# Mamba selective scan block followed by a normalised gated feed-forward layer

A Trainium2 kernel in raw Bass, and a series of changes to it. Each change is traced through the code, then its result is given.

The sequence is cut into chunks of 512 tokens, two per batch row, and every engine but the sync queue runs each `step` over 16 state units, each split into zones; `AT` places most of the non-scan jobs at (unit, zone) positions. The tensor engine projects, transposes and sums the states in PSUM, the scalar engine forms the log term of softplus, the decays and the copies out of PSUM, and the vector engine runs `tensor_tensor_scan`. GpSimd multiplies by the B and C rows for the states assigned to it, and the sync queue moves inputs, broadcast rows and results. In one step the scan of chunk c overlaps the preparation of chunk c + 1, the first norm and the gate and up products of chunk c - 1, and the down projection and second norm of chunk c - 2. Buffers are reused by parity or slot, and explicit semaphores counted per chunk and unit order the engines.

## The inputs

The reference program's inputs, by name, type and shape:

~~~text
L0_attn_x: float32 [16, 1024, 256]
L0_attn_W_xproj: float32 [96, 256]
L0_attn_W_dt: float32 [256, 64]
L0_attn_b_dt: float32 [256]
L0_attn_A_log: float32 [256, 16]
L0_attn_Dp: float32 [256]
L0_ffn_w_gate: int32 [768, 256]
L0_ffn_w_up: int32 [768, 256]
L0_ffn_w_down: int32 [256, 768]
~~~

## The kernel

This version passes the check below. Parts that the changes do not touch are left out, as marked.

~~~python
from contextlib import ExitStack
import concourse.bass as bass
from concourse import mybir
P = 128
F32 = mybir.dt.float32
BF16 = mybir.dt.bfloat16
F16 = mybir.dt.float16
I32 = mybir.dt.int32
ALU = mybir.AluOpType
ACT = mybir.ActivationFunctionType
T = 512
EPS = 1e-5
QUANT = 127.0
X1_SCALE = 2.0 ** 11
POOL_STATES = (0, 1, 2, 3, 4, 5, 6, 7, 9, 10, 11, 13, 14)
UB_AHEAD = 3
C_LAG = 1
CARRY_LAG = 0
CARRY_ZONE = 2
POOL_LAG = 1
SUM_LAG = {True: 3, False: 2}
AT = {
    "weights": (7, 1), "x_transposed": (0, 3), "x_out": (0, 0), "project": (1, 4), "rank_out": (2, 2),
    "bc_out": (2, 0), "project_dt": (4, 0), "softplus_abs": (5, 1), "softplus_exp": (5, 2),
    "softplus_log": (5, 3), "dt_of": (7, 2), "u_of": (10, 0), "u_transposed0": (12, 0), "u_out0": (13, 3),
    "u_transposed1": (14, 3), "u_out1": (14, 1), "z_out": (2, 2), "stats1": (3, 2), "mean1": (4, 2),
    "norm_log": (5, 1), "norm_exp": (5, 2), "shifts": (6, 1), "norm1_0": (5, 3), "norm1_1": (6, 0),
    "norm1_2": (6, 1), "norm1_3": (6, 3), "x1_transposed": (8, 2), "x1_high": (8, 1), "x1_low": (8, 2),
    "gate0": (9, 3), "gate1": (9, 3), "gate2": (10, 1), "gate3": (10, 1), "gate4": (10, 2), "gate5": (10, 2),
    "silu0": (9, 0), "silu1": (9, 0), "silu2": (9, 2), "silu3": (9, 2), "silu4": (10, 0), "silu5": (10, 0),
    "exp_table": (10, 0), "up0": (10, 2), "up1": (10, 2), "up2": (11, 1), "up3": (11, 3), "up4": (12, 2),
    "up5": (13, 4), "hidden0": (11, 0), "hidden1": (11, 0), "hidden2": (12, 0), "hidden3": (13, 0),
    "hidden4": (14, 2), "hidden5": (15, 0), "skip0": (8, 0), "skip1": (7, 2), "down0": (0, 2), "down1": (1, 0),
    "down2": (1, 2), "down3": (1, 2), "down4": (3, 1), "down5": (3, 1), "down6": (3, 1), "down7": (3, 2),
    "residual0": (2, 1), "residual1": (4, 2), "stats2": (5, 0), "mean2": (5, 1), "norm2_0": (9, 1),
    "norm2_1": (13, 3), "norm2_2": (15, 1), "norm2_3": (15, 1), "bc_turned": (9, 2), "bc_cols": (9, 3),
}
K_STATES = (3, 6, 7, 10, 13, 14, 15)
K_AHEAD = 2
K_SLOTS = 2
LATE = 12
STORE_AT = 10
DA_LEAD = {3: 2, 6: 3, 7: 3, 10: 3, 13: 2, 14: 2}
UB_SLOTS = 3
H_SLOTS = 8
def mamba_ffn_block(nc, x, w_xproj, w_dt, b_dt, a_log, d_skip, w_gate, w_up, w_down, out):
    BATCH, SEQ, D = x.shape
    N = a_log.shape[1]
    R = w_dt.shape[1]
    HID = w_gate.shape[0]
    DH = D // P
    NH = HID // P
    TT = T // P
    CHUNKS = BATCH * SEQ // T
    BC = 2 * N
    assert DH == 2 and SEQ == 2 * T and CHUNKS >= 4 and N == 16 and NH == 6 and R == 64 and R + 2 * BC == P
    NP = len(POOL_STATES)
    ND = N - NP
    DVE_STATES = [s for s in range(N) if s not in POOL_STATES]
    NK = len(K_STATES)
    B_STATES = [s for s in range(N) if s not in K_STATES]
    NB = N - NK
    B_RUNS = [[s for s in B_STATES if sum(k < s for k in K_STATES) == r] for r in range(NK + 1)]
    B_RUNS = [run for run in B_RUNS if run]
    RUN_OF = {s: r for r, run in enumerate(B_RUNS) for s in run}
    NR = len(B_RUNS)
# ... lines 67 to 72 left out
    SUM_ORDER = sorted(range(N), key=lambda s: (sum_at[s], s))
# ... lines 74 to 77 left out
    with ExitStack() as ctx:
        def sb(name, shape, dt):
            return ctx.enter_context(nc.sbuf_tensor(name, shape, dt))
        def ps(name, shape):
            return ctx.enter_context(nc.psum_tensor(name, shape, F32))
        def sem(name):
            return ctx.enter_context(nc.semaphore(name))
        ident = sb("ident", [P, P], F32)
        neg_a = sb("neg_a", [P, DH, N], F32)
        a_raw = sb("a_raw", [P, DH, N], F32)
        skip_raw = sb("skip_raw", [P, DH], F32)
        skip1 = sb("skip1", [P, DH], F32)
        skip_diag = sb("skip_diag", [P, DH, P], F32)
        w_xproj_rows = sb("w_xproj_rows", [R + BC, D], F32)
        w_dt_rows = sb("w_dt_rows", [P, DH, R], F32)
        wt_proj = sb("wt_proj", [P, DH, R + BC], F32)
        wt_dt = sb("wt_dt", [R + 1, DH, P], F32)
        wt_gate = sb("wt_gate", [P, DH, HID], F16)
        wt_up = sb("wt_up", [P, DH, HID], F16)
# ... lines 97 to 100 left out
        ROWS = slice(R, R + BC)
# ... lines 102 to 127 left out
        bc_dram = nc.dram_tensor("bc_rows_dram", (2, BC, T), F32, kind="Internal").ap()
# ... lines 129 to 147 left out
        s_wfloat = sem("s_wfloat")
        s_wt_ps = sem("s_wt_ps")
        s_wt = sem("s_wt")
        s_a_exp = sem("s_a_exp")
        s_neg_a = sem("s_neg_a")
        s_skip1 = sem("s_skip1")
        s_skip_diag = sem("s_skip_diag")
        s_xt_ps = sem("s_xt_ps")
        s_xt = sem("s_xt")
        s_proj_ps = sem("s_proj_ps")
        s_bt_ps = sem("s_bt_ps")
        s_rank = sem("s_rank")
        s_bt = sem("s_bt")
        s_dt_ps = sem("s_dt_ps")
        s_sp_abs = sem("s_sp_abs")
        s_sp_exp = sem("s_sp_exp")
        s_sp_log = sem("s_sp_log")
        s_dt = sem("s_dt")
        s_u = sem("s_u")
        s_rows = sem("s_rows")
        s_rows_dram = sem("s_rows_dram")
        s_b = [sem(f"s_b{r}") for r in range(NR)]
        s_ut_ps = sem("s_ut_ps")
        s_ut = sem("s_ut")
# ... lines 172 to 201 left out
        block = ctx.enter_context(nc.Block())
        def wait(eng, s, value):
            if value > 0:
                eng.wait_ge(s, value)
        waited = {}
        def first_wait(eng, s, value):
            first = value > waited.get((eng, s.name), 0)
            if first:
                waited[eng, s.name] = value
            return first
        def units(c, s):
            return N * c + (s + 1)
        def wait_hc(eng, c, s):
            if s in POOL_STATES:
                wait(eng, s_hc_pool, NP * c + (POOL_STATES.index(s) + 1))
            else:
                wait(eng, s_hc_dve, ND * c + (sum(q not in POOL_STATES for q in range(s)) + 1))
        C_WRAPPED = sum(s + C_LAG >= N for s in DVE_STATES)
        def c_after_norm(s):
            return (s + C_LAG) % N > AT["norm_exp"][0]
        def k_units(c, s):
            return NK * c + (K_STATES.index(s) + 1)
        def ub_slot(c, i):
            return (NB * c + i) % UB_SLOTS
        def k_slot(c, i):
            return (NK * c + i) % K_SLOTS
# ... lines 228 to 233 left out
        def unit_at(c, s, k, par):
            if s + k < 0:
                return c - 1, s + k + N, 1 - par
            if s + k >= N:
                return c + 1, s + k - N, 1 - par
            return c, s + k, par
        def sums(c, s):
            return N * c + (SUM_ORDER.index(s) + 1)
        def over_chunks(eng, step, tail):
# ... lines 243 to 248 left out
            tail(CHUNKS - 1)
        def due_at(s, zone):
            return lambda job: AT[job] == (s, zone)
        SMALL_LOADS = 4
        WEIGHT_BATCHES = 2 * DH + 2
        @block.sync
        def _(sp):
# ... lines 256 to 269 left out
            for q in range(DH):
                sp.dma_start(w_rows[2 + q].bitcast(I32), w_down[q * P:(q + 1) * P, :]).then_inc(s_w_in, 16)
            wait(sp, s_xt_ps, 1)
            sp.dma_start(x_in[:, :, :], x_chunks[1]).then_inc(s_x_in, 16)
            def store(c):
                sp.wait_ge(s_out_ready, TT * (c + 2))
                sp.dma_start(out_chunks[c],
                             res_n[:, :, :]).then_inc(s_out, 16)
            def load(c):
                wait(sp, s_xt_ps, c)
                sp.dma_start(x_in[:, :, :],
                             x_chunks[c]).then_inc(s_x_in, 16)
            def rows_out(c, par):
                sp.wait_ge(s_rows, c + 1)
                sp.dma_start(bc_dram[par], bc_rows[ROWS, :]).then_inc(s_rows_dram, 16)
                sp.wait_ge(s_rows_dram, 16 * (c + 1))
            def broadcast_b(c, r, par):
                first, last = B_RUNS[r][0], B_RUNS[r][-1]
                i, n = B_STATES.index(first), last + 1 - first
                if c > 0:
                    wait(sp, s_ub, NB * (c - 1) + i + n)
                sp.dma_start(b_bc[:, i:i + n, :], bc_dram[par:par + 1, first:last + 1, :].broadcast_to(
                    [P, n, T])).then_inc(s_b[r], 16)
            def broadcast_c(c, s, par):
                i = POOL_STATES.index(s)
                if c > 0:
                    wait(sp, s_hc_pool, NP * (c - 1) + i + 1)
                sp.dma_start(c_bc[:, i:i + 1, :],
                             bc_dram[par:par + 1, N + s:N + s + 1, :].broadcast_to(
# ... lines 299 to 301 left out
            def broadcasts(c, par, first, last):
                for unit, kind, which in sorted(freed):
                    if first <= unit < last:
                        (broadcast_c if kind else broadcast_b)(c, which, par)
            rows_out(0, 0)
            broadcasts(0, 0, -N, LATE)
            def step(c, par, batch, nxt, core, prev, last):
                if core:
                    broadcasts(c, par, LATE, 2 * N)
                if nxt and c + 2 < CHUNKS:
                    load(c + 2)
                if nxt:
                    rows_out(c + 1, 1 - par)
                    broadcasts(c + 1, 1 - par, -N, STORE_AT)
                if last:
                    store(c - 2)
                if nxt:
                    broadcasts(c + 1, 1 - par, STORE_AT, LATE)
# ... lines 320 to 326 left out
            sp.wait_ge(s_out, 16 * (CHUNKS + 2))
        @block.gpsimd
        def _(pool):
            nc.gpsimd.memset(ident[:, :], 0.0).then_inc(s_fill, 1)
            pool.wait_ge(s_fill, 1)
            nc.gpsimd.affine_select(out=ident[:, :], in_=ident[:, :], compare_op=ALU.not_equal, fill=1.0,
                                    base=0, pattern=[[-1, P]], channel_multiplier=1).then_inc(s_const, 1)
            def u_of(c, par):
                if first_wait(pool, s_dt, c + 1):
                    pool.wait_ge(s_dt, c + 1)
                nc.gpsimd.tensor_tensor(u[:, par, :, :], dt[:, par, :, :], x_t[:, par, :, :],
                                        ALU.mult).then_inc(s_u, 1)
            def times_b(c, s, par):
                i = B_STATES.index(s)
                if first_wait(pool, s_u, c + 1):
                    pool.wait_ge(s_u, c + 1)
                if first_wait(pool, s_b[RUN_OF[s]], 16 * (c + 1)):
                    pool.wait_ge(s_b[RUN_OF[s]], 16 * (c + 1))
                slot_freed(pool, B_STATES, c, i, UB_SLOTS)
                nc.gpsimd.tensor_tensor(ub[:, ub_slot(c, i), :, :], u[:, par, :, :],
                                        b_bc[:, i:i + 1, :].broadcast_to([P, DH, T]),
                                        ALU.mult).then_inc(s_ub, 2 if c == 0 and i == 1 else 1)
            def times_c(c, s, par, batch):
                i = POOL_STATES.index(s)
                if par == 0:
                    pool.wait_ge(s_carry, units(batch, s))
                elif first_wait(pool, s_scan, 2 * units(c, s)):
                    pool.wait_ge(s_scan, 2 * units(c, s))
                pool.wait_ge(s_c[i], 16 * (c + 1))
                nc.gpsimd.tensor_tensor(h[:, s % H_SLOTS, :, :], h[:, s % H_SLOTS, :, :],
                                        c_bc[:, i:i + 1, :].broadcast_to([P, DH, T]),
                                        ALU.mult).then_inc(s_hc_pool, 1)
            for s in range(1, UB_AHEAD):
                if s in B_STATES:
                    times_b(0, s, 0)
            def step(c, par, batch, nxt, core, prev, last):
                for s in range(N):
                    ca, sa, pa = unit_at(c, s, UB_AHEAD, par)
                    for zone in range(2):
                        due = due_at(s, zone)
                        if nxt and due("u_of"):
                            u_of(c + 1, 1 - par)
                        if zone == 0:
                            if core and (sa >= UB_AHEAD or nxt) and sa in B_STATES:
                                times_b(ca, sa, pa)
                        elif core and s - POOL_LAG in POOL_STATES:
                            times_c(c, s - POOL_LAG, par, batch)
            def tail(c):
                pass
            over_chunks(pool, step, tail)
        @block.scalar
        def _(act):
            nc.scalar.preload_act_table_set("natural_log_exp_and_others")
            act.wait_ge(s_xt_ps, 1)
            nc.scalar.copy(x_t[:, 0, :, :], p_m[:, :, :]).then_inc(s_xt, 1)
            act.wait_ge(s_wt_ps, 1)
            w_proj_t = p_y[:, 0, 0:DH * (R + BC)].rearrange("p (q r) -> p q r", q=DH)
            nc.scalar.copy(wt_proj[:, :, :], w_proj_t).then_inc(s_wt, 1)
            nc.scalar.copy(wt_dt[0:R, :, :], p_y[0:R, 1, 0:DH * P].rearrange(
                "p (q r) -> p q r", q=DH)).then_inc(s_wt, 1)
            ffn_weights = ([wt_gate[:, q, :] for q in range(DH)] + [wt_up[:, q, :] for q in range(DH)]
                           + [wt_down[:, 3 * q:3 * q + 3, :].rearrange("p j d -> p (j d)") for q in range(2)])
            def weights_out(n):
                act.wait_ge(s_wt_ps, n + 2)
                nc.scalar.copy(ffn_weights[n], p_m_flat[:, 0:HID]).then_inc(s_wt, 1)
            def x_out(c, par):
                act.wait_ge(s_xt_ps, c + 1)
                nc.scalar.copy(x_t[:, par, :, :], p_m[:, :, :]).then_inc(s_xt, 1)
            def rank_out(c):
                act.wait_ge(s_proj_ps, c + 1)
                nc.scalar.copy(rank_t[0:R, :], p_m[0:R, 0, :]).then_inc(s_rank, 1)
            def bc_out(c):
                act.wait_ge(s_proj_ps, c + 1)
                if first_wait(act, s_rows_dram, 16 * c):
                    act.wait_ge(s_rows_dram, 16 * c)
                wait(act, s_ones, 4)
                if first_wait(act, s_bt_ps, c):
                    act.wait_ge(s_bt_ps, c)
                nc.scalar.copy(bc_rows[ROWS, :], p_m[ROWS, 0, :]).then_inc(s_rows, 1)
            def bc_cols(c, par):
                act.wait_ge(s_bt_ps, c + 1)
                if first_wait(act, s_c_ps, ND * (c - 1)):
                    act.wait_ge(s_c_ps, ND * (c - 1))
                if first_wait(act, s_ubt, TT * NK * (c - 1)):
                    act.wait_ge(s_ubt, TT * NK * (c - 1))
                nc.scalar.copy(bc_t[:, par, :, :], p_bc[:, :, ROWS]).then_inc(s_bt, 1)
            def softplus_abs(c, par):
                act.wait_ge(s_dt_ps, c + 1)
                nc.scalar.activation(dt[:, par, :, :], p_m[:, :, :], ACT.Abs).then_inc(s_sp_abs, 1)
            def softplus_exp(c, par):
                act.wait_ge(s_sp_abs, c + 1)
                nc.scalar.activation(dt[:, par, :, :], dt[:, par, :, :], ACT.Exp, scale=-1.0).then_inc(s_sp_exp, 1)
            def softplus_log(c, par):
                act.wait_ge(s_sp_exp, c + 1)
                nc.scalar.activation(dt[:, par, :, :], dt[:, par, :, :], ACT.Ln, bias=1.0).then_inc(s_sp_log, 1)
            def carry(c, s):
                if first_wait(act, s_scan, 2 * units(c, s)):
                    act.wait_ge(s_scan, 2 * units(c, s))
                nc.scalar.copy(h_carry[:, s, :], h[:, s % H_SLOTS, :, T - 1]).then_inc(s_carry, 1)
            def decay(c, s, par, q):
                if first_wait(act, s_dt, c + 1):
                    act.wait_ge(s_dt, c + 1)
                if s in K_STATES:
                    i = K_STATES.index(s)
                    slot_freed(act, K_STATES, c, i, K_SLOTS)
                    da, done = da_k[:, k_slot(c, i), q, :], s_da_k[q]
                else:
                    if first_wait(act, s_scan, 2 * units(c, s) - 2 + q - 1):
                        act.wait_ge(s_scan, 2 * units(c, s) - 2 + q - 1)
                    da, done = p_da[:, q, :], s_da
                nc.scalar.activation(da, dt[:, par, q, :], ACT.Exp, scale=neg_a[:, q, s:s + 1]).then_inc(done, 1)
            def u_out(c, a):
                act.wait_ge(s_ut_ps, 2 * c + a + 1)
                if first_wait(act, s_ubt, TT * NK * c):
                    act.wait_ge(s_ubt, TT * NK * c)
                nc.scalar.copy(u_t[:, 2 * a:2 * a + 2, :], p_o[:, :, :]).then_inc(s_ut, 1)
            def times_b(c, s, par, half):
                i = K_STATES.index(s)
                if half == 0:
                    if first_wait(act, s_bt, c + 1):
                        act.wait_ge(s_bt, c + 1)
                    if first_wait(act, s_ut, 2 * (c + 1)):
                        act.wait_ge(s_ut, 2 * (c + 1))
                    if first_wait(act, s_ub_ps, DH * (k_units(c, s) - K_SLOTS)):
                        act.wait_ge(s_ub_ps, DH * (k_units(c, s) - K_SLOTS))
                for k in range(2 * half, 2 * half + 2):
                    nc.scalar.activation(ub_t[:, k_slot(c, i), k, :], u_t[:, k, :], ACT.Identity,
                                         scale=bc_t[:, par, k, s:s + 1]).then_inc(s_ubt, 1)
            def z_out(c):
                act.wait_ge(s_y, N * (c + 1))
                nc.scalar.copy(z[:, :, :], p_y_tok).then_inc(s_z, 1)
            def norm1(c, k, x1=x1):
                if first_wait(act, s_ln, c + 1):
# ... lines 460 to 463 left out
                nc.scalar.activation(x1[:, k, :], z[:, k, :], ACT.Identity, bias=shift[:, 0, k:k + 1],
                                     scale=rstd[:, 0, k:k + 1]).then_inc(s_x1, 1)
            def x1_high(c):
                act.wait_ge(s_x1t_ps, c + 1)
                nc.scalar.mul(x1_t[:, 0, :, :], p_m[:, :, :], X1_SCALE).then_inc(s_x1_hi, 1)
            def silu(c, j, bank=None, hid=hid):
                act.wait_ge(s_gate_ps, NH * c + (j + 1))
                nc.scalar.activation(hid[:, j, :], p_m[:, j % 2, :] if bank is None else bank, ACT.Silu,
                                     scale=1.0 / (QUANT * X1_SCALE)).then_inc(s_silu, 1)
            def exp_table():
                nc.scalar.preload_act_table_set("natural_log_exp_and_others")
            def norm_log(call, c1, c2, k=slice(0, 2), tiles=slice(0, TT)):
                wait(act, s_mean[0], c1)
                wait(act, s_mean[1], c2)
                nc.scalar.activation(log_var[:, k, tiles], mean_var[:, k, tiles, 1], ACT.Ln,
                                     bias=eps[:, :]).then_inc(s_log_var, 1)
            def norm_exp(call, k=slice(0, 2), tiles=slice(0, TT)):
                act.wait_ge(s_log_var, call)
                if call < CHUNKS:
# ... lines 483 to 507 left out
            act.wait_ge(s_skip1, 1)
            for q in range(DH):
                decay(0, 0, 0, q)
            bc_cols(0, 0)
            for a in range(2):
                u_out(0, a)
            act.wait_ge(s_const, 1)
            for q in range(DH):
                nc.scalar.mul(skip_diag[:, q, :], ident[:, :], skip1[:, q:q + 1]).then_inc(s_skip_diag, 1)
            def step(c, par, batch, nxt, core, prev, last):
                for s in range(N):
                    for zone in range(4):
                        due = due_at(s, zone)
                        if prev and due("z_out"):
                            z_out(c - 1)
                        if nxt and due("x_out"):
                            x_out(c + 1, 1 - par)
                        if nxt and due("rank_out"):
                            rank_out(c + 1)
                        if nxt and due("bc_out"):
                            bc_out(c + 1)
                        if nxt and due("bc_cols"):
                            bc_cols(c + 1, 1 - par)
                        for a in range(2):
                            if nxt and due(f"u_out{a}"):
                                u_out(c + 1, a)
                        if nxt and due("softplus_abs"):
                            softplus_abs(c + 1, 1 - par)
                        if nxt and due("softplus_exp"):
                            softplus_exp(c + 1, 1 - par)
                        if nxt and due("softplus_log"):
                            softplus_log(c + 1, 1 - par)
                        if (prev or last) and due("norm_log"):
                            norm_log(c, c if prev else 0, c - 1 if last else 0)
                        if (prev or last) and due("norm_exp"):
                            norm_exp(c)
                        for k in range(TT):
                            if prev and due(f"norm1_{k}"):
                                norm1(c - 1, k)
                        if prev and due("x1_high"):
                            x1_high(c - 1)
                        for j in range(NH):
                            if prev and due(f"silu{j}"):
                                silu(c - 1, j)
                        if prev and due("exp_table"):
                            exp_table()
                        for k in range(TT):
                            if last and due(f"norm2_{k}"):
                                norm2(c - 2, c, k)
                        if nxt and not prev and zone == 0 and s - AT["weights"][0] - 1 in range(WEIGHT_BATCHES):
                            weights_out(s - AT["weights"][0] - 1)
                        if zone % 2 == 0:
                            ck, sk, pk = unit_at(c, s, K_AHEAD, par)
                            if core and (sk >= K_AHEAD or nxt) and sk in K_STATES:
                                times_b(ck, sk, pk, zone // 2)
                        else:
                            for ahead in sorted({1, *DA_LEAD.values()}):
                                ce, se, pe_ = unit_at(c, s, ahead, par)
                                if DA_LEAD.get(se, 1) == ahead and core and (se >= ahead or nxt):
                                    decay(ce, se, pe_, zone // 2)
                        if zone == CARRY_ZONE:
                            cq, sq, pq = unit_at(c, s, -CARRY_LAG, par)
                            if pq == 0 and (core if s >= CARRY_LAG else prev):
                                carry(cq, sq)
# ... lines 572 to 592 left out
        def _(dve):
            nc.vector.memset(rank_t[R:R + 1, :], 1.0).then_inc(s_ones, 1)
            nc.vector.memset(mean_var[:, 1, :, :], 1.0).then_inc(s_ones, 1)
            nc.vector.memset(eps[:, :], EPS).then_inc(s_ones, 1)
            nc.vector.memset(bc_rows[:, :], 0.0).then_inc(s_ones, 1)
            dve.wait_ge(s_a_exp, 1)
            nc.vector.tensor_scalar_mul(neg_a[:, :, :], neg_a[:, :, :], -1.0).then_inc(s_neg_a, 1)
            nc.vector.tensor_scalar_add(skip1[:, :], skip_raw[:, :], 1.0).then_inc(s_skip1, 1)
            def weights_to_float():
                dve.wait_ge(s_w_in, 16 * len(w_rows))
                for rows in w_rows:
                    nc.vector.tensor_copy(rows, rows.bitcast(I32)).then_inc(s_wfloat, 1)
            def dt_of(c, par):
                dve.wait_ge(s_sp_log, c + 1)
                nc.vector.scalar_tensor_tensor(dt[:, par, :, :], p_m[:, :, :], 0.0, dt[:, par, :, :],
                                               ALU.max, ALU.add).then_inc(s_dt, 1)
            def scan(c, s, par, batch, q):
                if s in K_STATES:
                    dve.wait_ge(s_ub_ps, DH * (k_units(c, s) - 1) + q + 1)
                    dve.wait_ge(s_da_k[q], k_units(c, s))
                    da, dbx = da_k[:, k_slot(c, K_STATES.index(s)), q, :], p_da[:, q, :]
                else:
                    i = B_STATES.index(s)
                    dve.wait_ge(s_da, DH * (NB * c + i) + q + 1)
                    if c == 0 and s == 0:
                        dve.wait_ge(s_ub_first, 1)
                    elif q == 0:
                        dve.wait_ge(s_ub, NB * c + (i + 1))
                    da, dbx = p_da[:, q, :], ub[:, ub_slot(c, i), q, :]
                if q == 0:
                    ch, sh, _ = unit_at(c, s, -H_SLOTS, par)
                    if ch >= 0:
                        if first_wait(dve, s_y, sums(ch, sh)):
                            dve.wait_ge(s_y, sums(ch, sh))
                if par == 0:
                    initial = 0.0
                else:
                    initial = h_carry[:, s, q:q + 1]
                    if q == 0:
                        dve.wait_ge(s_carry, units(batch, s))
                nc.vector.tensor_tensor_scan(h[:, s % H_SLOTS, q, :], da, dbx, initial, ALU.mult, ALU.add).then_inc(s_scan, 1)
            def times_c(c, s, par, batch):
                i = DVE_STATES.index(s)
# ... lines 636 to 640 left out
                nc.vector.tensor_tensor(h[:, s % H_SLOTS, :, :], h[:, s % H_SLOTS, :, :],
                                        p_c[:, :, :].broadcast_to([P, DH, T]),
                                        ALU.mult).then_inc(s_hc_dve, 1)
            def norm_stats(k, src, tiles=range(TT)):
                for t in tiles:
                    nc.vector.bn_stats(stats[:, k, t, :], src[:, t, :]).then_inc(s_stats[k], 1)
            def norm_mean(k, tiles=range(TT)):
                for t in tiles:
                    ins = nc.vector.bn_aggr(mean_var[:, k, t, :], stats[:, k, t, :])
                ins.then_inc(s_mean[k], 1)
            def shifts(call, k=slice(0, 2), tiles=slice(0, TT)):
                dve.wait_ge(s_rstd, call)
                nc.vector.scalar_tensor_tensor(shift[:, k, tiles], mean_var[:, k, tiles, 0], -1.0,
                                               p_rstd[:, k, tiles], ALU.mult, ALU.mult).then_inc(s_ln, 1)
            def x1_low(c):
                dve.wait_ge(s_x1_hi, c + 1)
                nc.vector.scalar_tensor_tensor(x1_t[:, 1, :, :], p_m[:, :, :], X1_SCALE, x1_t[:, 0, :, :],
                                               ALU.mult, ALU.subtract).then_inc(s_x1_lo, 1)
            def hidden(c, j, bank=None, hid=hid):
                dve.wait_ge(s_up_ps, NH * c + (j + 1))
                nc.vector.scalar_tensor_tensor(hid[:, j, :], p_m[:, j % 2, :] if bank is None else bank,
                                               1.0 / (QUANT * X1_SCALE), hid[:, j, :],
                                               ALU.mult, ALU.mult).then_inc(s_hid, 1)
            def residual(c, a, x1=x1):
                dve.wait_ge(s_o_ps, TT * c + 2 * (a + 1))
                dve.wait_ge(s_out_ready, TT * c + 2 * (a + 1))
                nc.vector.scalar_tensor_tensor(
                    res[:, 2 * a:2 * a + 2, :], p_o[:, :, :], 1.0 / QUANT,
                    x1[:, 2 * a:2 * a + 2, :], ALU.mult, ALU.add).then_inc(s_res, 1)
            weights_to_float()
            dt_of(0, 0)
            dve.wait_ge(s_dt, 1)
            dve.wait_ge(s_xt, 1)
            nc.vector.tensor_tensor(u[:, 0, :, :], dt[:, 0, :, :], x_t[:, 0, :, :], ALU.mult).then_inc(s_u, 1)
            dve.wait_ge(s_u, 1)
            dve.wait_ge(s_b[0], 16)
            nc.vector.tensor_tensor(ub[:, 0, :, :], u[:, 0, :, :], b_bc[:, 0:1, :].broadcast_to([P, DH, T]),
                                    ALU.mult).then_inc(s_ub_first, 1)
            def step(c, par, batch, nxt, core, prev, last):
                for s in range(N):
                    cb, sb_, pb = unit_at(c, s, -1, par)
                    last_unit = core and s > 0 or prev and s == 0
                    for zone in range(3):
                        due = due_at(s, zone)
                        if last:
                            for a in range(2):
                                if due(f"residual{a}"):
                                    residual(c - 2, a)
                        if prev and due("stats1"):
                            dve.wait_ge(s_z, c)
                            norm_stats(0, z)
                        if last and due("stats2"):
                            if first_wait(dve, s_res, 2 * (c - 1)):
                                dve.wait_ge(s_res, 2 * (c - 1))
                            norm_stats(1, res)
                        if nxt and due("dt_of"):
                            dt_of(c + 1, 1 - par)
                        if (prev or last) and due("shifts"):
                            shifts(c)
                        if prev and due("x1_low"):
                            x1_low(c - 1)
                        if prev and due("mean1"):
                            norm_mean(0)
                        if last and due("mean2"):
                            norm_mean(1)
                        for j in range(NH):
                            if prev and due(f"hidden{j}"):
                                hidden(c - 1, j)
                        if prev and AT["mean1"] == (s, zone + 1):
                            dve.wait_ge(s_stats[0], TT * c)
                        if last and AT["mean2"] == (s, zone + 1):
                            dve.wait_ge(s_stats[1], TT * (c - 1))
                        if zone == 0:
                            if core:
                                scan(c, s, par, batch, 0)
                        elif zone == 1:
                            if core:
                                scan(c, s, par, batch, 1)
                        elif last_unit and sb_ not in POOL_STATES:
                            times_c(cb, sb_, pb, batch)
# ... lines 721 to 749 left out
        def _(pe):
            pe.wait_ge(s_const, 1)
            pe.wait_ge(s_x_in, 16)
            for q in range(DH):
# ... lines 754 to 757 left out
            for q in range(DH):
                nc.tensor.transpose(p_y[:, 0, q * (R + BC):(q + 1) * (R + BC)],
                                    w_xproj_rows[:, q * P:(q + 1) * P], ident[0:R + BC, 0:R + BC])
            for q in range(DH):
                ins = nc.tensor.transpose(p_y[0:R, 1, q * P:(q + 1) * P], w_dt_rows[:, q, :], ident[:, :])
            ins.then_inc(s_wt_ps, 1)
            def weights_transposed(n):
                if n == 0:
                    pe.wait_ge(s_wfloat, len(w_rows))
                    if first_wait(pe, s_dt, 2):
                        pe.wait_ge(s_dt, 2)
                else:
                    pe.wait_ge(s_wt, 2 + n)
                for b in range(NH):
                    if n < 2 * DH:
                        rows = w_rows[n // DH].rearrange("p (j d) -> p j d", d=D)
                        block = rows[:, b, (n % DH) * P:(n % DH + 1) * P]
                    else:
                        j = 3 * (n - 2 * DH) + b // DH
                        block = w_rows[2 + b % DH][:, j * P:(j + 1) * P]
                    ins = nc.tensor.transpose(p_m_flat[:, b * P:(b + 1) * P], block, ident[:, :])
                ins.then_inc(s_wt_ps, 1)
            def x_transposed(c):
                pe.wait_ge(s_x_in, 16 * (c + 1))
                if c < 2:
                    wait(pe, s_dt, c)
                elif c == 2:
                    pe.wait_ge(s_wt, 2 + WEIGHT_BATCHES)
                else:
                    wait(pe, s_hid, NH * (c - 2))
                for q in range(DH):
                    for k in range(TT):
                        ins = nc.tensor.transpose(p_m[:, q, k * P:(k + 1) * P],
                                                  x_in[:, k, q * P:(q + 1) * P], ident[:, :])
                ins.then_inc(s_xt_ps, 1)
            def project(c, par):
                pe.wait_ge(s_xt, c + 1)
                for q in range(DH):
                    ins = nc.tensor.matmul(p_m[0:R + BC, 0, :], wt_proj[:, q, :], x_t[:, par, q, :],
                                           start=(q == 0), stop=(q == DH - 1))
                ins.then_inc(s_proj_ps, 1)
            def project_dt(c):
                pe.wait_ge(s_rank, c + 1)
                if first_wait(pe, s_rows, c + 1):
# ... lines 802 to 805 left out
            def u_transposed(c, par, a):
                if a == 0:
                    if first_wait(pe, s_u, c + 1):
                        pe.wait_ge(s_u, c + 1)
                    if first_wait(pe, s_bt, c + 1):
                        pe.wait_ge(s_bt, c + 1)
                else:
                    if first_wait(pe, s_ut, 2 * c + 1):
                        pe.wait_ge(s_ut, 2 * c + 1)
                for k in range(2):
                    for q in range(DH):
                        t = (2 * a + k) * P
                        ins = nc.tensor.transpose(p_o[:, k, q * P:(q + 1) * P], u[:, par, q, t:t + P], ident[:, :])
                ins.then_inc(s_ut_ps, 1)
# ... lines 820 to 829 left out
            def broadcast_c(c, s, par, normed=0):
# ... lines 831 to 840 left out
                ins.then_inc(s_c_ps, 1)
            def bc_turned(c):
                if first_wait(pe, s_rows, c + 1):
                    pe.wait_ge(s_rows, c + 1)
                if first_wait(pe, s_res, 2 * (c - 2)):
                    pe.wait_ge(s_res, 2 * (c - 2))
                for k in range(TT):
                    ins = nc.tensor.transpose(p_bc[:, k, :], bc_rows[:, k * P:(k + 1) * P], ident[:, :])
                ins.then_inc(s_bt_ps, 1)
            def sum_states(c, s, par):
# ... lines 851 to 854 left out
                for k in range(TT):
                    for q in range(DH):
                        ins = nc.tensor.matmul(p_y_tok[:, k, q * P:(q + 1) * P],
                                               h[:, s % H_SLOTS, q, k * P:(k + 1) * P], ident[:, :],
                                               start=(s == SUM_ORDER[0] and k % 2 == 0 and q == 0),
                                               stop=(s == SUM_ORDER[-1]),
                                               is_transpose=True, skip_group_check=True)
                ins.then_inc(s_y, 1)
            def skip(c, par, a):
                for k in range(2 * a, 2 * a + 2):
                    for q in range(DH):
                        nc.tensor.matmul(p_y_tok[:, k, q * P:(q + 1) * P],
                                         x_t[:, par, q, k * P:(k + 1) * P], skip_diag[:, q, :],
                                         start=False, stop=False, skip_group_check=True)
            def x1_transposed(c, nxt, last, x1=x1):
                pe.wait_ge(s_x1, TT * (c + 1))
                if nxt:
                    if first_wait(pe, s_dt, c + 3):
                        pe.wait_ge(s_dt, c + 3)
                elif last:
                    wait(pe, s_hid, NH * c)
                for q in range(DH):
                    for k in range(TT):
                        ins = nc.tensor.transpose(p_m[:, q, k * P:(k + 1) * P],
                                                  x1[:, k, q * P:(q + 1) * P], ident[:, :])
                ins.then_inc(s_x1t_ps, 1)
            def gate(c, j):
# ... lines 882 to 900 left out
            def down(c, k, half, turned, hid=hid):
                if k == 0 and half == 0:
                    pe.wait_ge(s_hid, NH * (c + 1))
                    wait(pe, s_bt, turned)
                    wait(pe, s_ut, 2 * turned)
                if k % 2 == 0 and half == 0:
                    if first_wait(pe, s_res, 2 * c + k // 2):
# ... lines 908 to 915 left out
            pe.wait_ge(s_ones, 4)
            pe.wait_ge(s_small_in, 16 * SMALL_LOADS)
            project_dt(0)
            bc_turned(0)
            for a in range(2):
                u_transposed(0, 0, a)
            pe.wait_ge(s_skip_diag, 2)
            def step(c, par, batch, nxt, core, prev, last):
                for s in range(N):
                    for zone in range(5):
                        due = due_at(s, zone)
                        if last:
                            for i in range(2 * TT):
                                if due(f"down{i}"):
                                    down(c - 2, i // 2, i % 2, c + 1 if core else CHUNKS)
                        if nxt and due("x_transposed"):
                            x_transposed(c + 1)
                        if nxt and due("project"):
                            project(c + 1, 1 - par)
                        if nxt and due("project_dt"):
                            project_dt(c + 1)
                        if nxt and due("bc_turned"):
                            bc_turned(c + 1)
                        for a in range(2):
                            if nxt and due(f"u_transposed{a}"):
                                u_transposed(c + 1, 1 - par, a)
                        for a in range(2):
                            if core and due(f"skip{a}"):
                                skip(c, par, a)
                        if prev and due("x1_transposed"):
                            x1_transposed(c - 1, nxt, last)
                        if nxt and not prev and zone == 2 and s - AT["weights"][0] in range(WEIGHT_BATCHES):
                            weights_transposed(s - AT["weights"][0])
                        for j in range(NH):
                            if prev and due(f"gate{j}"):
                                gate(c - 1, j)
                        for j in range(NH):
                            if prev and due(f"up{j}"):
                                up(c - 1, j)
                        if zone == 0 and core and s in K_STATES:
                            ub_transposed(c, s, 1)
                        if zone == 1:
                            cb, sb_, pb = unit_at(c, s, -C_LAG, par)
                            if (core if s >= C_LAG else prev) and sb_ in DVE_STATES:
                                broadcast_c(cb, sb_, pb, c if c_after_norm(sb_) else c - 1)
                        if zone == 3 and core and s + 1 in K_STATES:
                            ub_transposed(c, s + 1, 0)
                        if zone in (2, 4):
                            lag = SUM_LAG[zone == 2]
                            cy, sy, py = unit_at(c, s, -lag, par)
                            if (sy in POOL_STATES) == (zone == 2) and (core and s >= lag or prev and s < lag):
                                sum_states(cy, sy, py)
# ... lines 968 to 1010 left out
_INS = ['L0_attn_x', 'L0_attn_W_xproj', 'L0_attn_W_dt', 'L0_attn_b_dt', 'L0_attn_A_log', 'L0_attn_Dp',
        'L0_ffn_w_gate', 'L0_ffn_w_up', 'L0_ffn_w_down']
def kernel(**inputs):
# ... lines 1014 to 1019 left out
    for name in _INS:
        a = _np.ascontiguousarray(inputs[name])
        arrays[f"in_{name}"] = a
        args.append(nc.dram_tensor(f"in_{name}", a.shape, _mybir.dt.from_np(a.dtype), kind="ExternalInput").ap())
    out = nc.dram_tensor("out_x", inputs['L0_attn_x'].shape, _mybir.dt.float32, kind="ExternalOutput").ap()
# ... lines 1025 to 1028 left out
~~~

## The check

Each version is built for the chip and then run in the instruction-level simulator with its race detector on. The run must end, and the outputs must be finite and agree with the reference within bounds. A version can fail by a data race (a PSUM bank conflict among them), a semaphore race, a deadlock, NaN or inf, wrong values, a read of memory that it has not written, or a refusal by the build. The simulator fills memory that was never written with NaN and refuses most reads of bytes that still belong to an earlier tile.

## Change 1, to the kernel above

This one passes the check and is taken as given; some later changes start from it.

~~~diff
--- before.py
+++ after.py
@@ -12,7 +12,7 @@
 EPS = 1e-5
 QUANT = 127.0
 X1_SCALE = 2.0 ** 11
-POOL_STATES = (0, 1, 2, 3, 4, 5, 6, 7, 9, 10, 11, 13, 14)
+POOL_STATES = (0, 1, 2, 3, 4, 5, 7, 9, 10, 11, 13, 14)
 UB_AHEAD = 3
 C_LAG = 1
 CARRY_LAG = 0
@@ -20,27 +20,27 @@
 POOL_LAG = 1
 SUM_LAG = {True: 3, False: 2}
 AT = {
-    "weights": (7, 1), "x_transposed": (0, 3), "x_out": (0, 0), "project": (1, 4), "rank_out": (2, 2),
-    "bc_out": (2, 0), "project_dt": (4, 0), "softplus_abs": (5, 1), "softplus_exp": (5, 2),
-    "softplus_log": (5, 3), "dt_of": (7, 2), "u_of": (10, 0), "u_transposed0": (12, 0), "u_out0": (13, 3),
-    "u_transposed1": (14, 3), "u_out1": (14, 1), "z_out": (2, 2), "stats1": (3, 2), "mean1": (4, 2),
-    "norm_log": (5, 1), "norm_exp": (5, 2), "shifts": (6, 1), "norm1_0": (5, 3), "norm1_1": (6, 0),
-    "norm1_2": (6, 1), "norm1_3": (6, 3), "x1_transposed": (8, 2), "x1_high": (8, 1), "x1_low": (8, 2),
-    "gate0": (9, 3), "gate1": (9, 3), "gate2": (10, 1), "gate3": (10, 1), "gate4": (10, 2), "gate5": (10, 2),
-    "silu0": (9, 0), "silu1": (9, 0), "silu2": (9, 2), "silu3": (9, 2), "silu4": (10, 0), "silu5": (10, 0),
-    "exp_table": (10, 0), "up0": (10, 2), "up1": (10, 2), "up2": (11, 1), "up3": (11, 3), "up4": (12, 2),
-    "up5": (13, 4), "hidden0": (11, 0), "hidden1": (11, 0), "hidden2": (12, 0), "hidden3": (13, 0),
-    "hidden4": (14, 2), "hidden5": (15, 0), "skip0": (8, 0), "skip1": (7, 2), "down0": (0, 2), "down1": (1, 0),
-    "down2": (1, 2), "down3": (1, 2), "down4": (3, 1), "down5": (3, 1), "down6": (3, 1), "down7": (3, 2),
-    "residual0": (2, 1), "residual1": (4, 2), "stats2": (5, 0), "mean2": (5, 1), "norm2_0": (9, 1),
-    "norm2_1": (13, 3), "norm2_2": (15, 1), "norm2_3": (15, 1), "bc_turned": (9, 2), "bc_cols": (9, 3),
+    "weights": (7, 1), "x_transposed": (0, 3), "x_out": (0, 3), "project": (2, 2), "rank_out": (3, 1),
+    "bc_out": (2, 2), "project_dt": (4, 2), "softplus_abs": (5, 1), "softplus_exp": (5, 3),
+    "softplus_log": (6, 0), "dt_of": (8, 0), "u_of": (8, 1), "u_transposed0": (12, 3), "u_out0": (13, 3),
+    "u_transposed1": (14, 3), "u_out1": (14, 3), "z_out": (2, 0), "stats1": (4, 0), "mean1": (4, 2),
+    "norm_log": (5, 1), "norm_exp": (5, 1), "shifts": (6, 1), "norm1_0": (6, 0), "norm1_1": (6, 1),
+    "norm1_2": (6, 1), "norm1_3": (7, 2), "x1_transposed": (8, 2), "x1_high": (8, 1), "x1_low": (8, 2),
+    "gate0": (9, 3), "gate1": (9, 3), "gate2": (10, 1), "gate3": (10, 1), "gate4": (10, 1), "gate5": (10, 1),
+    "silu0": (9, 2), "silu1": (10, 0), "silu2": (10, 0), "silu3": (10, 0), "silu4": (10, 0), "silu5": (10, 0),
+    "exp_table": (10, 0), "up0": (10, 1), "up1": (10, 1), "up2": (11, 4), "up3": (12, 3), "up4": (13, 0),
+    "up5": (13, 2), "hidden0": (11, 0), "hidden1": (11, 0), "hidden2": (11, 2), "hidden3": (12, 2),
+    "hidden4": (14, 2), "hidden5": (14, 2), "skip0": (8, 2), "skip1": (8, 0), "down0": (0, 2), "down1": (1, 0),
+    "down2": (1, 0), "down3": (2, 0), "down4": (3, 1), "down5": (3, 2), "down6": (3, 2), "down7": (3, 2),
+    "residual0": (2, 2), "residual1": (4, 2), "stats2": (5, 0), "mean2": (5, 1), "norm2_0": (9, 2),
+    "norm2_1": (14, 1), "norm2_2": (14, 1), "norm2_3": (15, 1), "bc_turned": (8, 1), "bc_cols": (10, 2),
 }
 K_STATES = (3, 6, 7, 10, 13, 14, 15)
 K_AHEAD = 2
 K_SLOTS = 2
-LATE = 12
-STORE_AT = 10
-DA_LEAD = {3: 2, 6: 3, 7: 3, 10: 3, 13: 2, 14: 2}
+LATE = 10
+STORE_AT = 5
+DA_LEAD = {6: 3, 7: 3, 10: 3, 13: 2, 14: 2}
 UB_SLOTS = 3
 H_SLOTS = 8
 def mamba_ffn_block(nc, x, w_xproj, w_dt, b_dt, a_log, d_skip, w_gate, w_up, w_down, out):
@@ -919,7 +919,6 @@
             bc_turned(0)
             for a in range(2):
                 u_transposed(0, 0, a)
-            pe.wait_ge(s_skip_diag, 2)
             def step(c, par, batch, nxt, core, prev, last):
                 for s in range(N):
                     for zone in range(5):
~~~

## Change 2, to the kernel above

~~~diff
--- before.py
+++ after.py
@@ -22,7 +22,7 @@
 AT = {
     "weights": (7, 1), "x_transposed": (0, 3), "x_out": (0, 0), "project": (1, 4), "rank_out": (2, 2),
     "bc_out": (2, 0), "project_dt": (4, 0), "softplus_abs": (5, 1), "softplus_exp": (5, 2),
-    "softplus_log": (5, 3), "dt_of": (7, 2), "u_of": (10, 0), "u_transposed0": (12, 0), "u_out0": (13, 3),
+    "softplus_log": (5, 3), "dt_of": (7, 2), "u_mult": (8, 0), "dt_out": (7, 3), "u_transposed0": (12, 0), "u_out0": (13, 3),
     "u_transposed1": (14, 3), "u_out1": (14, 1), "z_out": (2, 2), "stats1": (3, 2), "mean1": (4, 2),
     "norm_log": (5, 1), "norm_exp": (5, 2), "shifts": (6, 1), "norm1_0": (5, 3), "norm1_1": (6, 0),
     "norm1_2": (6, 1), "norm1_3": (6, 3), "x1_transposed": (8, 2), "x1_high": (8, 1), "x1_low": (8, 2),
@@ -162,6 +162,7 @@
         s_sp_abs = sem("s_sp_abs")
         s_sp_exp = sem("s_sp_exp")
         s_sp_log = sem("s_sp_log")
+        s_dt_sum = sem("s_dt_sum")
         s_dt = sem("s_dt")
         s_u = sem("s_u")
         s_rows = sem("s_rows")
@@ -331,11 +332,6 @@
             pool.wait_ge(s_fill, 1)
             nc.gpsimd.affine_select(out=ident[:, :], in_=ident[:, :], compare_op=ALU.not_equal, fill=1.0,
                                     base=0, pattern=[[-1, P]], channel_multiplier=1).then_inc(s_const, 1)
-            def u_of(c, par):
-                if first_wait(pool, s_dt, c + 1):
-                    pool.wait_ge(s_dt, c + 1)
-                nc.gpsimd.tensor_tensor(u[:, par, :, :], dt[:, par, :, :], x_t[:, par, :, :],
-                                        ALU.mult).then_inc(s_u, 1)
             def times_b(c, s, par):
                 i = B_STATES.index(s)
                 if first_wait(pool, s_u, c + 1):
@@ -363,9 +359,6 @@
                 for s in range(N):
                     ca, sa, pa = unit_at(c, s, UB_AHEAD, par)
                     for zone in range(2):
-                        due = due_at(s, zone)
-                        if nxt and due("u_of"):
-                            u_of(c + 1, 1 - par)
                         if zone == 0:
                             if core and (sa >= UB_AHEAD or nxt) and sa in B_STATES:
                                 times_b(ca, sa, pa)
@@ -419,6 +412,9 @@
             def softplus_log(c, par):
                 act.wait_ge(s_sp_exp, c + 1)
                 nc.scalar.activation(dt[:, par, :, :], dt[:, par, :, :], ACT.Ln, bias=1.0).then_inc(s_sp_log, 1)
+            def dt_out(c, par):
+                act.wait_ge(s_dt_sum, c)
+                nc.scalar.copy(dt[:, par, :, :], p_m[:, :, :]).then_inc(s_dt, 1)
             def carry(c, s):
                 if first_wait(act, s_scan, 2 * units(c, s)):
                     act.wait_ge(s_scan, 2 * units(c, s))
@@ -537,6 +533,8 @@
                             softplus_exp(c + 1, 1 - par)
                         if nxt and due("softplus_log"):
                             softplus_log(c + 1, 1 - par)
+                        if nxt and due("dt_out"):
+                            dt_out(c + 1, 1 - par)
                         if (prev or last) and due("norm_log"):
                             norm_log(c, c if prev else 0, c - 1 if last else 0)
                         if (prev or last) and due("norm_exp"):
@@ -604,8 +602,13 @@
                     nc.vector.tensor_copy(rows, rows.bitcast(I32)).then_inc(s_wfloat, 1)
             def dt_of(c, par):
                 dve.wait_ge(s_sp_log, c + 1)
-                nc.vector.scalar_tensor_tensor(dt[:, par, :, :], p_m[:, :, :], 0.0, dt[:, par, :, :],
-                                               ALU.max, ALU.add).then_inc(s_dt, 1)
+                nc.vector.scalar_tensor_tensor(p_m[:, :, :], p_m[:, :, :], 0.0, dt[:, par, :, :],
+                                               ALU.max, ALU.add).then_inc(s_dt_sum, 1)
+            def u_mult(c, par):
+                dve.wait_ge(s_dt_sum, c)
+                if first_wait(dve, s_xt, c + 1):
+                    dve.wait_ge(s_xt, c + 1)
+                nc.vector.tensor_tensor(u[:, par, :, :], p_m[:, :, :], x_t[:, par, :, :], ALU.mult).then_inc(s_u, 1)
             def scan(c, s, par, batch, q):
                 if s in K_STATES:
                     dve.wait_ge(s_ub_ps, DH * (k_units(c, s) - 1) + q + 1)
@@ -668,7 +671,9 @@
                     res[:, 2 * a:2 * a + 2, :], p_o[:, :, :], 1.0 / QUANT,
                     x1[:, 2 * a:2 * a + 2, :], ALU.mult, ALU.add).then_inc(s_res, 1)
             weights_to_float()
-            dt_of(0, 0)
+            dve.wait_ge(s_sp_log, 1)
+            nc.vector.scalar_tensor_tensor(dt[:, 0, :, :], p_m[:, :, :], 0.0, dt[:, 0, :, :],
+                                           ALU.max, ALU.add).then_inc(s_dt, 1)
             dve.wait_ge(s_dt, 1)
             dve.wait_ge(s_xt, 1)
             nc.vector.tensor_tensor(u[:, 0, :, :], dt[:, 0, :, :], x_t[:, 0, :, :], ALU.mult).then_inc(s_u, 1)
@@ -695,6 +700,8 @@
                             norm_stats(1, res)
                         if nxt and due("dt_of"):
                             dt_of(c + 1, 1 - par)
+                        if nxt and due("u_mult"):
+                            u_mult(c + 1, 1 - par)
                         if (prev or last) and due("shifts"):
                             shifts(c)
                         if prev and due("x1_low"):
@@ -764,6 +771,8 @@
             def weights_transposed(n):
                 if n == 0:
                     pe.wait_ge(s_wfloat, len(w_rows))
+                    if first_wait(pe, s_u, 2):
+                        pe.wait_ge(s_u, 2)
                     if first_wait(pe, s_dt, 2):
                         pe.wait_ge(s_dt, 2)
                 else:
@@ -780,6 +789,7 @@
             def x_transposed(c):
                 pe.wait_ge(s_x_in, 16 * (c + 1))
                 if c < 2:
+                    wait(pe, s_u, c)
                     wait(pe, s_dt, c)
                 elif c == 2:
                     pe.wait_ge(s_wt, 2 + WEIGHT_BATCHES)
@@ -871,6 +881,8 @@
                 if nxt:
                     if first_wait(pe, s_dt, c + 3):
                         pe.wait_ge(s_dt, c + 3)
+                    if first_wait(pe, s_u, c + 3):
+                        pe.wait_ge(s_u, c + 3)
                 elif last:
                     wait(pe, s_hid, NH * c)
                 for q in range(DH):
~~~

The change has `dt_of` leave its sum in `p_m`, from which `u_mult` on the vector engine forms `u` and `dt_out` on the scalar engine fills `dt`. Two things are to be checked: whether the `p_m` reads of `dt_out` and `u_mult`, both gated by `s_dt_sum`, are kept off the same bank at once, and whether `u_mult` overwrites a `u` slot only after its earlier readers finish.

`p_m` holds 2 × 512 fp32 per partition, 4096 bytes, so a whole read covers two banks on all 128 partitions. In step 0 `dt_of(1)` at (7, 2) leaves the sum there and makes `s_dt_sum` 1. `dt_out(1)`, at (7, 3) on the scalar queue, waits for `s_dt_sum` 1 and reads all of `p_m`. `u_mult(1)`, at (8, 0) on the vector queue, waits for the same 1 and for `s_xt` 2, then reads all of `p_m`. That `s_xt` count comes from `x_out(1)` at (0, 0), ahead of `dt_out` on the scalar queue, so it says nothing about `dt_out`. One increment therefore releases both readers, and no wait separates them. The Trainium skill's PSUM page counts a ScalarE read beside a VectorE read of one bank and quadrant as a collision that corrupts data, so this harms a chip too.

The `u` slot is safe. `u_mult(2)` rewrites slot 0 after `scan(0, 12)` waited for `s_ub` 9, the last Pool product of chunk 0. Its `s_xt` 3 follows `x_transposed(2)`, queued behind both preamble `u_transposed` calls. The shared read of `p_m` decides: a data race.

Verdict: it fails with a data race.

Result: the version failed with a data race.

~~~text
PsumBankConflict: PSUM bank conflict (core 0): DVE READ(p_m) and the earlier Activation READ(p_m) both use PSUM bank 6, partitions 0-31, and nothing orders them: the earlier instruction is Activation instruction #59 and engine DVE is only synchronized with Activation instructions through #54. Two engines may not access one 2048-byte PSUM bank within the same 32-partition quadrant at the same time, reads included and whether or not their bytes overlap (here partitions 0-127 on Activation and 0-127 on DVE): the bank is one single-ported RAM per partition and the hardware does not arbitrate. On trn2 the NEFF runs to completion and NRT reports TRAINIUM_NC_ERROR_TYPE_PSUM_COLLISION (NRT_EXEC_COMPLETED_WITH_ERR, code 1004), a colliding read can return corrupted data and a colliding Activation or DVE write is mostly dropped; measured for every pairing of a PE write, an Activation read or write and a DVE read or write in one block, clean across quadrants and across banks. Order the two with a semaphore wait, or put them on different banks. (neuron-cc's scheduler fences such pairs, in a pass concourse does not run; Tile serializes the accesses to each PSUM bank.)
[cut]
~~~

## Change 3, on top of change 1

~~~diff
--- before.py
+++ after.py
@@ -20,28 +20,29 @@
 POOL_LAG = 1
 SUM_LAG = {True: 3, False: 2}
 AT = {
-    "weights": (7, 1), "x_transposed": (0, 3), "x_out": (0, 3), "project": (2, 2), "rank_out": (3, 1),
-    "bc_out": (2, 2), "project_dt": (4, 2), "softplus_abs": (5, 1), "softplus_exp": (5, 3),
-    "softplus_log": (6, 0), "dt_of": (8, 0), "u_of": (8, 1), "u_transposed0": (12, 3), "u_out0": (13, 3),
+    "weights": (7, 1), "x_transposed": (0, 3), "x_out": (0, 1), "project": (2, 1), "rank_out": (3, 1),
+    "bc_out": (3, 0), "project_dt": (4, 2), "softplus_abs": (5, 1), "softplus_exp": (6, 1),
+    "softplus_log": (6, 2), "dt_of": (7, 2), "u_of": (9, 0), "u_transposed0": (11, 0), "u_out0": (14, 1),
     "u_transposed1": (14, 3), "u_out1": (14, 3), "z_out": (2, 0), "stats1": (4, 0), "mean1": (4, 2),
-    "norm_log": (5, 1), "norm_exp": (5, 1), "shifts": (6, 1), "norm1_0": (6, 0), "norm1_1": (6, 1),
-    "norm1_2": (6, 1), "norm1_3": (7, 2), "x1_transposed": (8, 2), "x1_high": (8, 1), "x1_low": (8, 2),
+    "norm_log": (5, 1), "norm_exp": (5, 1), "shifts": (6, 0), "norm1_0": (6, 0), "norm1_1": (6, 0),
+    "norm1_2": (6, 0), "norm1_3": (6, 3), "x1_transposed": (8, 1), "x1_high": (8, 0), "x1_low": (9, 0),
     "gate0": (9, 3), "gate1": (9, 3), "gate2": (10, 1), "gate3": (10, 1), "gate4": (10, 1), "gate5": (10, 1),
-    "silu0": (9, 2), "silu1": (10, 0), "silu2": (10, 0), "silu3": (10, 0), "silu4": (10, 0), "silu5": (10, 0),
-    "exp_table": (10, 0), "up0": (10, 1), "up1": (10, 1), "up2": (11, 4), "up3": (12, 3), "up4": (13, 0),
-    "up5": (13, 2), "hidden0": (11, 0), "hidden1": (11, 0), "hidden2": (11, 2), "hidden3": (12, 2),
-    "hidden4": (14, 2), "hidden5": (14, 2), "skip0": (8, 2), "skip1": (8, 0), "down0": (0, 2), "down1": (1, 0),
-    "down2": (1, 0), "down3": (2, 0), "down4": (3, 1), "down5": (3, 2), "down6": (3, 2), "down7": (3, 2),
-    "residual0": (2, 2), "residual1": (4, 2), "stats2": (5, 0), "mean2": (5, 1), "norm2_0": (9, 2),
-    "norm2_1": (14, 1), "norm2_2": (14, 1), "norm2_3": (15, 1), "bc_turned": (8, 1), "bc_cols": (10, 2),
+    "silu0": (9, 0), "silu1": (9, 2), "silu2": (10, 1), "silu3": (10, 1), "silu4": (10, 1), "silu5": (10, 1),
+    "exp_table": (10, 1), "up0": (10, 2), "up1": (10, 2), "up2": (12, 0), "up3": (12, 2), "up4": (13, 0),
+    "up5": (13, 1), "hidden0": (11, 0), "hidden1": (11, 0), "hidden2": (12, 1), "hidden3": (13, 0),
+    "hidden4": (14, 2), "hidden5": (15, 0), "skip0": (7, 2), "skip1": (6, 4), "x_scaled0": (1, 1),
+    "x_scaled1": (6, 2), "down0": (0, 3), "down1": (0, 4), "down2": (1, 0), "down3": (2, 0), "down4": (3, 1),
+    "down5": (3, 1), "down6": (3, 2), "down7": (3, 2), "residual0": (3, 0), "residual1": (4, 2),
+    "stats2": (5, 0), "mean2": (5, 1), "norm2_0": (9, 2), "norm2_1": (13, 2), "norm2_2": (15, 0),
+    "norm2_3": (15, 1), "bc_turned": (8, 2), "bc_cols": (9, 3),
 }
-K_STATES = (3, 6, 7, 10, 13, 14, 15)
+K_STATES = (6, 7, 10, 13, 14, 15)
 K_AHEAD = 2
 K_SLOTS = 2
-LATE = 10
-STORE_AT = 5
-DA_LEAD = {6: 3, 7: 3, 10: 3, 13: 2, 14: 2}
-UB_SLOTS = 3
+LATE = 14
+STORE_AT = 10
+DA_LEAD = {6: 3, 7: 3, 10: 3, 13: 2}
+UB_SLOTS = 6
 H_SLOTS = 8
 def mamba_ffn_block(nc, x, w_xproj, w_dt, b_dt, a_log, d_skip, w_gate, w_up, w_down, out):
     BATCH, SEQ, D = x.shape
@@ -87,7 +88,7 @@
         a_raw = sb("a_raw", [P, DH, N], F32)
         skip_raw = sb("skip_raw", [P, DH], F32)
         skip1 = sb("skip1", [P, DH], F32)
-        skip_diag = sb("skip_diag", [P, DH, P], F32)
+        x_s = sb("x_s", [P, DH, T], F32)
         w_xproj_rows = sb("w_xproj_rows", [R + BC, D], F32)
         w_dt_rows = sb("w_dt_rows", [P, DH, R], F32)
         wt_proj = sb("wt_proj", [P, DH, R + BC], F32)
@@ -151,7 +152,8 @@
         s_a_exp = sem("s_a_exp")
         s_neg_a = sem("s_neg_a")
         s_skip1 = sem("s_skip1")
-        s_skip_diag = sem("s_skip_diag")
+        s_xs = sem("s_xs")
+        s_skip = sem("s_skip")
         s_xt_ps = sem("s_xt_ps")
         s_xt = sem("s_xt")
         s_proj_ps = sem("s_proj_ps")
@@ -392,6 +394,11 @@
             def x_out(c, par):
                 act.wait_ge(s_xt_ps, c + 1)
                 nc.scalar.copy(x_t[:, par, :, :], p_m[:, :, :]).then_inc(s_xt, 1)
+            def x_scaled(c, par, q):
+                act.wait_ge(s_xt, c + 1)
+                if first_wait(act, s_skip, 2 * c):
+                    act.wait_ge(s_skip, 2 * c)
+                nc.scalar.mul(x_s[:, q, :], x_t[:, par, q, :], skip1[:, q:q + 1]).then_inc(s_xs, 1)
             def rank_out(c):
                 act.wait_ge(s_proj_ps, c + 1)
                 nc.scalar.copy(rank_t[0:R, :], p_m[0:R, 0, :]).then_inc(s_rank, 1)
@@ -511,9 +518,6 @@
             bc_cols(0, 0)
             for a in range(2):
                 u_out(0, a)
-            act.wait_ge(s_const, 1)
-            for q in range(DH):
-                nc.scalar.mul(skip_diag[:, q, :], ident[:, :], skip1[:, q:q + 1]).then_inc(s_skip_diag, 1)
             def step(c, par, batch, nxt, core, prev, last):
                 for s in range(N):
                     for zone in range(4):
@@ -522,6 +526,9 @@
                             z_out(c - 1)
                         if nxt and due("x_out"):
                             x_out(c + 1, 1 - par)
+                        for q in range(DH):
+                            if core and due(f"x_scaled{q}"):
+                                x_scaled(c, par, q)
                         if nxt and due("rank_out"):
                             rank_out(c + 1)
                         if nxt and due("bc_out"):
@@ -861,11 +868,14 @@
                                                is_transpose=True, skip_group_check=True)
                 ins.then_inc(s_y, 1)
             def skip(c, par, a):
+                if a == 0:
+                    pe.wait_ge(s_xs, 2 * (c + 1))
                 for k in range(2 * a, 2 * a + 2):
                     for q in range(DH):
-                        nc.tensor.matmul(p_y_tok[:, k, q * P:(q + 1) * P],
-                                         x_t[:, par, q, k * P:(k + 1) * P], skip_diag[:, q, :],
-                                         start=False, stop=False, skip_group_check=True)
+                        ins = nc.tensor.matmul(p_y_tok[:, k, q * P:(q + 1) * P],
+                                               x_s[:, q, k * P:(k + 1) * P], ident[:, :],
+                                               start=False, stop=False, is_transpose=True, skip_group_check=True)
+                ins.then_inc(s_skip, 1)
             def x1_transposed(c, nxt, last, x1=x1):
                 pe.wait_ge(s_x1, TT * (c + 1))
                 if nxt:
~~~

The change replaces the `skip_diag` matmuls with accumulating transposes of a scaled copy `x_s`, takes state 3 out of `K_STATES`, sets `UB_SLOTS` to 6 and retunes the schedule. Two things are to be checked: whether both `skip` halves, in the order `AT` issues them, read `x_s` only after `x_scaled` wrote it, and whether `x_scaled` rewrites `x_s` only after both halves have read it.

`x_scaled0` sits at (1, 1) and writes `x_s[:, 0, :]`; `x_scaled1` sits at (6, 2) and writes `x_s[:, 1, :]`. Each adds 1 to `s_xs`. On the tensor queue `skip1` is at (6, 4) and `skip0` at (7, 2), so the half with a = 1 is issued first. The wait `pe.wait_ge(s_xs, 2 * (c + 1))` stands under `if a == 0:` and is therefore issued only with the second half.

In step 0, `skip(0, 0, 1)` reads k = 2 and 3 without it. The q = 0 rows happen to be covered: `project_dt(1)` at (4, 2) waits for `s_rank` 2, and `rank_out(1)` at (3, 1) follows `x_scaled0`. The next matmul, k = 2 with q = 1, reads `x_s[:, 1, 256:384]`, which `x_scaled1` may still be writing. In chunk 0 those bytes were never written before.

Rewriting is guarded. Each half's last matmul adds 1 to `s_skip`, two per chunk, and matmuls complete in program order by the Trainium skill's TensorE page. `x_scaled(c, par, 0)` waits for `2 * c`, both halves of every earlier chunk. The unguarded q = 1 read of `x_s` is a data race.

Verdict: it fails with a data race.

Result: the version failed with a data race.

~~~text
RaceCondition: Single-core race (core 0)
READ(x_s) without proper synchronization with prior op WRITE(x_s) which is Activation instruction #49, but this READ is only synchronized with Activation instructions through #46.
Prior Instruction I-3136 : ACT Activation wait:S[s_xt]>=1 out=[dt.float32@x_s_set+512:[[1024, 128], [1, 512]]] in=[dt.float32@x_t_set+512:[[2048, 128], [1, 512]], 0, dt.float32@skip1_set+1:[[2, 128], [1, 1]], 0] func=ActivationFunctionType.Identity  update:S[s_xs]++1
Current Instruction I-13656 :  PE Matmult out=[dt.float32@p_y_set+640:[[1024, 128], [1, 128]]] in=[dt.float32@ident_set:[[128, 128], [1, 128]], dt.float32@x_s_set+768:[[1024, 128], [1, 128]]] start_tensor_calc=False stop_tensor_calc=False is_transpose=True tile_size=(128, 128) tile_position=(0, 0) 
~~~

## Change 4, on top of change 1

~~~diff
--- before.py
+++ after.py
@@ -12,7 +12,7 @@
 EPS = 1e-5
 QUANT = 127.0
 X1_SCALE = 2.0 ** 11
-POOL_STATES = (0, 1, 2, 3, 4, 5, 7, 9, 10, 11, 13, 14)
+POOL_STATES = (0, 1, 2, 3, 4, 5, 6, 7, 9, 10, 11, 13, 14)
 UB_AHEAD = 3
 C_LAG = 1
 CARRY_LAG = 0
@@ -38,9 +38,9 @@
 K_STATES = (3, 6, 7, 10, 13, 14, 15)
 K_AHEAD = 2
 K_SLOTS = 2
-LATE = 10
-STORE_AT = 5
-DA_LEAD = {6: 3, 7: 3, 10: 3, 13: 2, 14: 2}
+LATE = 12
+STORE_AT = 10
+DA_LEAD = {3: 2, 6: 3, 7: 3, 10: 3, 13: 2, 14: 2}
 UB_SLOTS = 3
 H_SLOTS = 8
 def mamba_ffn_block(nc, x, w_xproj, w_dt, b_dt, a_log, d_skip, w_gate, w_up, w_down, out):
@@ -919,6 +919,7 @@
             bc_turned(0)
             for a in range(2):
                 u_transposed(0, 0, a)
+            pe.wait_ge(s_skip_diag, 2)
             def step(c, par, batch, nxt, core, prev, last):
                 for s in range(N):
                     for zone in range(5):
~~~

The change returns state 6 to `POOL_STATES`, sets `LATE`, `STORE_AT` and `DA_LEAD` to 12, 10 and the table with state 3, and restores `pe.wait_ge(s_skip_diag, 2)`, keeping the present `AT`. Two things are to be checked: whether the sync queue's order of `broadcasts`, `load`, `rows_out` and `store` lets every wait be met, and whether `decay` for state 3 writes only a freed `da_k` slot.

In step c the sync queue first issues chunk c's broadcasts from unit 12 up, so all of chunk c's rows stand ahead of chunk c + 1's. `load(c + 2)` waits for `x_transposed(c + 1)` at (0, 3), and `rows_out(c + 1)` for `bc_out` at (2, 2). Chunk c + 1's broadcasts below unit 12 wait for Pool products of chunk c. Pool first needs a chunk c + 1 row at s = 13, for `times_b` of state 0, so work that frees units below 12 is never held by it. `store(c - 2)` waits for `norm2`, last called at (15, 1); the units 10 and 11 behind it serve step c + 1. The restored `s_skip_diag` wait is met: the scalar preamble before those two multiplies needs preamble work of the other engines, and the tensor work among it is queued ahead of that wait.

State 3 is K index 0, so `k_slot` gives 7c mod 2, last held by state 14 of chunk c - 1. Lead 2 issues its `decay` at s = 1. At s = 15 of the step before, `decay(c, 0)` with q = 0 waited for `s_scan` 32c - 1. State 14's scans are numbers 32c - 3 and 32c - 2, so the slot is free. Chunk 0 finds it unused.

Verdict: it passes the check.

Result: the version passed the check.
